# A change to a kernel

A Trainium2 kernel in raw Bass. Each change is traced through the code before it is run; then its result is given, and at the end why.

## The inputs

From the reference program:

~~~python
kernel_name = 'mk_flamingo_gated_d2_seqx_r4_414dc5'
~~~

The reference program's inputs, by name, type and shape:

~~~text
x: float32 [8, 112, 256]
ctx_768: float32 [8, 375, 192]
g_xattn: float32 [2]
g_ffn: float32 [2]
L0_xattn_Wq: float32 [256, 256]
L0_xattn_bq: float32 [256]
L0_xattn_Wk: float32 [192, 256]
L0_xattn_bk: float32 [256]
L0_xattn_Wv: float32 [192, 256]
L0_xattn_bv: float32 [256]
L0_xattn_Wo: float32 [256, 256]
L0_xattn_bo: float32 [256]
L0_ffn_ln_gamma: float32 [256]
L0_ffn_ln_beta: float32 [256]
L0_ffn_abel_w: float32 [256, 256]
L0_ffn_abel_b: float32 [256]
L0_ffn_moe_gate_w: float32 [256, 8]
L0_ffn_moe_gate_b: float32 [8]
L0_ffn_ew1: float32 [8, 256, 512]
L0_ffn_eb1: float32 [8, 512]
L0_ffn_ew2: float32 [8, 512, 256]
L0_ffn_eb2: float32 [8, 256]
L0_ffn_gens: float32 [3, 256, 256]
L0_ffn_gc_w: float32 [512, 1]
L0_ffn_gc_b: float32 [1]
L1_xattn_Wq: float32 [256, 1024]
L1_xattn_Wk: float32 [192, 1024]
L1_xattn_Wv: float32 [192, 1024]
L1_xattn_Wo: float32 [1024, 256]
L1_xattn_bo: float32 [256]
L1_xattn_q_down: float32 [256, 32]
L1_xattn_q_up: float32 [32, 1024]
L1_xattn_q_alpha: float32 [1]
L1_xattn_k_down: float32 [192, 32]
L1_xattn_k_up: float32 [32, 1024]
L1_xattn_k_alpha: float32 [1]
L1_xattn_v_down: float32 [192, 32]
L1_xattn_v_up: float32 [32, 1024]
L1_xattn_v_alpha: float32 [1]
L1_xattn_o_down: float32 [1024, 32]
L1_xattn_o_up: float32 [32, 256]
L1_xattn_o_alpha: float32 [1]
L1_xattn_Wk_ipa: float32 [192, 1024]
L1_xattn_Wv_ipa: float32 [192, 1024]
L1_ffn_Wg_s: float32 [512, 256]
L1_ffn_Wu_s: float32 [512, 256]
L1_ffn_Wd_s: float32 [256, 512]
L1_ffn_Wg: float32 [8, 512, 256]
L1_ffn_Wu: float32 [8, 512, 256]
L1_ffn_Wd: float32 [8, 256, 512]
L1_ffn_Wr: float32 [8, 256]
L1_ffn_rb: float32 [8]
~~~

## The kernel

This version passes the check below. Parts that the changes do not touch are left out, as marked.

~~~python
from contextlib import ExitStack
import concourse.bass as bass
from concourse import mybir
F32 = mybir.dt.float32
F16 = mybir.dt.float16
U32 = mybir.dt.uint32
ALU = mybir.AluOpType
ACT = mybir.ActivationFunctionType
AX = mybir.AxisListType
B, S, C = 8, 112, 256
KV, CKV = 375, 192
H = 16
K2 = CKV - 128
CHUNK = 125
NCH = KV // CHUNK
T = B * S
HT = T // 2
E = 8
FF = 512
NM = FF // 128
WS = 64.0
CLAMP = 10000.0
EPS = 1e-5
IPA = 4
ORG = KV - IPA
RANK = 32
HS = 16.0
OS = 16.0
SQ, DEG = 2, 8
# ... lines 30 to 32 left out
for _n, _l in (("bq", C), ("bo0", C), ("abel_b", C), ("gate_b", E), ("bo1", C), ("rb", E)):
    ROW[_n] = (_at, _l)
    _at += _l
ROWS = _at
PA0 = {"Wq": (0, C), "Wo": (2 * C, C), "abel": (4 * C, C), "gate": (6 * C, E), "router1": (6 * C + 2 * E, E)}
# ... lines 38 to 43 stand in the diff
LN_SMALL = 7
class Layer:
    def __init__(self, index, dim):
        self.index, self.dim = index, dim
        self.width = H * dim
# ... lines 49 to 62 left out
        if index == 0:
            at = {0: 0, 1: 3, 2: 5, 3: 7, 4: 9, 5: 11}
            out_at = {0: 5, 1: 8}
        else:
            at = {n: min(15, n) for n in range(len(self.front))}
            out_at = {0: 4, 1: 5, 2: 11}
        self.steps = [[] for _ in range(H)]
        for n, u in enumerate(self.front):
            self.steps[at[n]].append(("front", u))
        for n, u in enumerate(self.out):
            self.steps[out_at[n]].append(("out", u))
    def units(self, kinds):
        n, found = 0, []
        for h in range(H):
            for kind, u in self.steps[h]:
                if kind in kinds:
                    found.append((h, kind, u, n))
# ... lines 80 to 83 left out
def build(nc, a, out):
    ctx = ExitStack()
    with ctx:
# ... lines 87 to 92 left out
        ZA = sb("Z", [128, B, C])
        Z = ZA[0:S]
# ... lines 95 to 100 left out
        W1 = sb("W1", [128, 2, 8 * 1024], F16)
# ... lines 102 to 107 left out
        SC = flat[0:S, 768:768 + 2 * KV].rearrange("p (a n) -> p a n", a=2)
        OB = flat[0:S, 1536:1536 + 1024]
        PT = flat[0:CHUNK, 2560:2560 + 2 * NCH * S].bitcast(F16)\
# ... lines 111 to 127 left out
        lora_s = sb("lora_s", [128, 4])
# ... lines 129 to 141 left out
        gam = sb("gam", [S, 4, C])
        b1 = sb("b1", [128, E, NM])
        bcur = sb("bcur", [128, 2, NM])
        KI = sb("KI", [128, 2, 8, B * IPA], F16)
# ... lines 146 to 150 left out
        pb = [ctx.enter_context(nc.psum_tensor(f"pb{i}", [128, 512], F32)) for i in range(8)]
        SB_, TB_, OBK, GB = pb[0:2], pb[2:4], pb[4:6], pb[6:8]
        wdB = ZA[:, :, :].rearrange("p b c -> p (b c)")[:, 0:2 * T].rearrange("p (a n) -> p a n", a=2)
        wd_dram = [nc.dram_tensor(f"wd_scratch{l}", [E, 2, HT], F32).ap() for l in range(2)]
        vi_dram = nc.dram_tensor("vi_scratch", [B * IPA, 2, 1024], F16).ap()
        kT = [[KT[:, (2 * p + q) * 3000:(2 * p + q + 1) * 3000].rearrange("p (t k) -> p t k", t=8)
               for q in range(2)] for p in range(2)]
        MW = KT[:, :].rearrange("p (u q n) -> p u q n", u=2, q=2)
# ... lines 159 to 165 stand in the diff
        RT = KF[:, 2, :].rearrange("p (q g k n) -> p q g k n", q=2, g=3, k=2)
        RF = KF[:, 3, :].bitcast(F32).rearrange("p (g k n) -> p g k n", g=3, k=2)
        eyes = qflat[:, 0:(DEG - 1) * 128].rearrange("p (t n) -> p t n", n=128)
        eye = sg[:, :, :].rearrange("p a b -> p (a b)")[:, 0:512]
        def w0(name, q, k):
# ... lines 171 to 177 left out
        names = """x_in small_in ident_set const_set ones_set below_set
            tanh_done lora_scale
            chunk_lora_mm chunk_added chunk_hi chunk_lo
            ln_stats ln_aggr ln_small ln_sqrt ln_norm ln_tmm ln_thi ln_tlo
            ipa_mm ipa_hi ipa_lo ipa_stored ipa_ctx ffn mix halves0 halves1""".split()
        s = {n: sem(n) for n in names}
        s["chunk_in"] = [sem(f"chunk_in{i}") for i in range(STAGES)]
        for L in range(2):
# ... lines 186 to 188 left out
            for n in """m_in0 m_in1 m_hi m_lo u_mm u_act u_wt u_hf u_hi u_lo d_mm wd_mm wd_act wd_lo wd_out
                    w_in0 w_in1 moved rt_mm rt_lg rt_m8 rt_i8 rt_sm rt_wd rt_act f_mm f_act f_dve""".split():
                s[f"{n}_{L}"] = sem(f"{n}_{L}")
# ... lines 192 to 194 left out
        LD = VF[0:3 * RANK, 0:DOWN_N + UP_N]
        LO, at = {}, 0
        for factor, length in (("qd", C), ("kd", 256), ("vd", 256), ("od", 1024),
                               ("qu", 1024), ("ku", 1024), ("vu", 1024), ("ou", C)):
            LO[factor] = at
            at += length
        def lo_(name, c0, n):
            return LD[:, LO[name] + c0:LO[name] + c0 + n]
        chunks0 = [
            (128, PA0_N, a["pa0"], W0[:, 0, :], W0[:, 1, :], []),
            (128, 6 * C, a["kv0"], WKV0[:, 0:3, :].rearrange("p a n -> p (a n)"),
             [(slice(0, 128), 0, 2 * C, WKV0[:, 3, :]),
              (slice(K2, 128), 2 * C, 2 * C, WKV0[K2:128, 1, :]),
              (slice(K2 + 32, K2 + 33), 4 * C, 2 * C, WKV0[K2 + 32:K2 + 33, 2, :])], []),
            (1, ROWS, a["rows"], RW[:, 0, :], RW[:, 1, :], []),
            (E, C, a["eb2"], eb2[:, 0, :], eb2[:, 1, :], []),
        ]
        for k in range(2):
            for g in range(2):
                c0, c1 = g * 4 * KV, (g + 1) * 4 * KV
                low = slice(0, K2 if k else 128)
                chunks0.append((128, 4 * KV, a["ctxT"][k, :, c0:c1], cT[:, 0, k, c0:c1],
                                [(low, 0, 4 * KV, cT[low, 1, k, c0:c1])], []))
        half = UP_N // 2
        lora_cols = [(0, DOWN_N), (DOWN_N, half), (DOWN_N + half, half)]
        LORA_CHUNKS = len(lora_cols)
        chunks1 = []
        for j, (c0, w) in enumerate(lora_cols):
            rows = slice(2 * RANK, 3 * RANK) if j == 0 else slice(RANK, 2 * RANK)
            chunks1.append((3 * RANK, w, a["lora"][:, c0:c0 + w], LD[:, c0:c0 + w],
                            [(rows, 0, w, LD[rows, c0:c0 + w])], []))
        def context_cut(dst, j):
            hi = dst[:, 0, j * 2048:(j + 1) * 2048]
            return hi, [(slice(0, 128), 0, 1024, dst[:, 1, j * 2048:j * 2048 + 1024]),
                        (slice(K2, 128), 1024, 1024, hi[K2:128, 1024:2048])]
# ... lines 230 to 242 stand in the diff
        chunks = chunks0 + chunks1
        lora_before = [sum(len(c[5]) for c in chunks[:n]) for n in range(len(chunks) + 1)]
        def staged(n, c0, w):
            o = (n % STAGES) * CHUNK_N + c0
            return flat[0:chunks[n][0], o:o + w]
        def chunks_sync(sp, first, last):
            for n in range(first, last):
                if n >= STAGES:
                    sp.wait_ge(s["chunk_lo"], n - STAGES + 1)
# ... lines 252 to 300 stand in the diff
            st_, ag_, sm_, nn_ = s["ln_stats"], s["ln_aggr"], s["ln_small"], s["ln_norm"]
            if r:
                dve.wait_ge(nn_, B * r)
            for b in range(B):
                dve.bn_stats(stats[:, b, :], src[:, b, :]).then_inc(st_, 1)
# ... lines 306 to 310 left out
            dve.tensor_scalar(lnc[:, 0, :], mv[:, :, 1], EPS, None, ALU.add).then_inc(sm_, 1)
# ... lines 312 to 318 left out
            dve.tensor_scalar(lnc[:, 5, :], lnc[:, 4, :], -0.5, 1.5, ALU.mult, ALU.add).then_inc(sm_, 1)
# ... lines 320 to 322 left out
            for b in range(B):
                dve.tensor_scalar(dst[:, b, :], src[:, b, :], mv[:, b, 0:1], lnc[:, 6, b:b + 1],
                                  ALU.subtract, ALU.mult).then_inc(nn_, 1)
# ... lines 326 to 329 left out
        def turn_tensor(pe, r, src):
            for n, (k, g) in enumerate(GROUPS):
# ... lines 332 to 334 left out
                for j in range(4):
                    mm = pe.transpose(GB[i % 2][:, j * S:(j + 1) * S], src[:, 4 * g + j, k * 128:(k + 1) * 128],
                                      identf[0:S, 0:S])
                mm.then_inc(s["ln_tmm"], 1)
# ... lines 339 to 354 left out
        def counts(L):
            F, U = len(L.front), len(L.front) + len(L.out)
# ... lines 357 to 359 left out
        def unit_numbers(L, where, bv, bs):
# ... lines 361 to 369 left out
            found, done = [], 0
# ... lines 371 to 374 left out
        def prologue_units(L):
            found, done = [], 0
# ... lines 377 to 380 left out
        def tail_units(L):
            F, U, hiF, hiU = counts(L)
            n0, h0 = 2 * F + (B - 2) * U + len(L.out), 2 * hiF + (B - 2) * hiU + (hiU - hiF)
            found, done = [], 0
# ... lines 385 to 388 left out
        def front_done(L, bv, bs, which):
            F, U, _, _ = counts(L)
            last = {"q": len(L.q_units), "k": len(L.q_units) + len(L.k_units),
# ... lines 392 to 401 left out
        def context_products(w, j, cols, tokens):
            if w is WKV0:
                at = [w[:, n, j * C:(j + 1) * C][:, cols] for n in range(4)]
            else:
                first, second = (w[:, q, j * 2048:(j + 1) * 2048] for q in range(2))
                at = [first[:, 0:1024][:, cols], first[:, 1024:2048][:, cols], first[:, 1024:2048][:, cols],
# ... lines 408 to 410 left out
        def attention_tensor(pe, L):
# ... lines 412 to 419 left out
            def unit(kind, u, n, ns, bv, bs, behind=1):
# ... lines 421 to 423 left out
                if u[0] == "q":
                    for t in range(L.qt):
                        i = 0
                        for k in range(2):
                            for qa, qb in PARTS:
                                mm = pe.matmul(bank[:, t * S:(t + 1) * S], wq(qa, k, u[1] * 4 + t),
# ... lines 430 to 432 left out
                        if l == 0:
                            for q in range(2):
                                mm = pe.matmul(bank[:, t * S:(t + 1) * S], row("bq", q)[:, t * 128:(t + 1) * 128],
                                               ones16[:, 0:S], start=False, stop=(q == 1))
                elif u[0] == "k":
                    pairs = context_products(kv, kj, slice(u[1] * 128, (u[1] + 1) * 128),
                                             lambda q, k: cT[:, q, k, bass.ds(bv * KV, L.keys)])
                    for i, (w, c) in enumerate(pairs):
                        mm = pe.matmul(bank[:, 0:L.keys], w, c, start=(i == 0), stop=(i == 4))
                elif u[0] == "v":
# ... lines 443 to 445 left out
                    for i, (w, c) in enumerate(pairs):
                        mm = pe.matmul(bank[0:m, 0:L.vw], c, w, start=(i == 0), stop=(i == 4))
                elif u[0] == "i":
                    pe.wait_ge(g_free, front_done(L, bv, bs, "q"))
                    for h in range(H):
                        dst = bank[0:S, h * 2 * IPA:(h + 1) * 2 * IPA].rearrange("p (q j) -> p q j", q=2)
                        for qa in range(2):
                            mm = pe.matmul(dst, qz[:, bs % 2, qa, h, :], KI[:, :, h // 2, bass.ds(bv * IPA, IPA)],
                                           start=(qa == 0), stop=(qa == 1))
                elif u[0] == "t":
                    if u[1] == 0:
                        pe.wait_ge(s[f"o_rd{l}"], (bv + 1) * L.groups)
                    for j in range(L.qt):
                        c0 = (u[1] * 4 + j) * 128
                        mm = pe.transpose(bank[:, j * S:(j + 1) * S], OB[:, c0:c0 + 128], identf[0:S, 0:S])
                else:
                    pe.wait_ge(g_free, n - behind + 1)
                    i, last = 0, 3 * L.tiles - 1
# ... lines 464 to 467 left out
                    for q in range(2):
                        mm = pe.matmul(bank[0:S, 0:C], (os16 if l else ones16)[:, 0:S], row(f"bo{l}", q), start=False, stop=(q == 1))
                mm.then_inc(g_mm, 1)
            def scores(bv, bs, h):
# ... lines 472 to 478 left out
                for n, (qa, qb) in enumerate(PARTS):
                    mm = pe.matmul(SB_[st % 2][0:S, 0:L.keys], qz[:, bs % 2, qa, h, :],
                                   kT[bs % 2][qb][:, h // L.per_tile, 0:L.keys], start=(n == 0), stop=(n == 2))
                mm.then_inc(s[f"s_mm{l}"], 1)
            def turn(i, st):
# ... lines 484 to 486 left out
                for c in range(NCH):
                    mm = pe.transpose(TB_[st % 2][0:CHUNK, c * S:(c + 1) * S],
                                      P_[:, st % 2, c * CHUNK:(c + 1) * CHUNK], identf[0:S, 0:S])
                mm.then_inc(s[f"t_mm{l}"], 1)
            def weigh(bv, bs, h):
# ... lines 492 to 500 left out
                for c in range(NCH):
                    for qa in range(2):
                        mm = pe.matmul(psum_out(L, gs, h), PT[:, st % 2, qa, c, :],
# ... lines 504 to 506 left out
            def batch(where, bv, bs):
                todo = unit_numbers(L, where, bv, bs)
                at = {u: ns for _, kind, u, n, ns, _ in todo if kind == "out"}
# ... lines 510 to 543 left out
        def attention_scalar(act, L):
            l = L.index
            g_mm, g_hi = s[f"g_mm{l}"], s[f"g_hi{l}"]
            def unit(kind, u, n, ns, bv, bs):
# ... lines 548 to 560 left out
                elif u[0] == "k":
                    act.activation(kT[bs % 2][0][:, u[1], 0:L.keys], bank[:, 0:L.keys], ACT.Copy,
                                   scale=1.0 / WS).then_inc(g_hi, 1)
# ... lines 564 to 572 left out
            def exps(bv, bs, h):
# ... lines 574 to 579 left out
                src = SC[:, st % 2, :] if l == 0 else SB_[st % 2][0:S, 0:L.keys]
                act.activation(P_[:, st % 2, 0:L.keys], src, ACT.Exp, bias=nm[:, st % 4:st % 4 + 1],
                               scale=1.0 if l else -1.0,
# ... lines 583 to 905 left out
        SUM = [pb[4:6], pb[6:8]]
        def experts_tensor(pe, l, n, stage="rest"):
            def work(kind, ev, es, half):
                if kind == "up":
# ... lines 910 to 912 left out
                    for m in range(NM):
                        for part in range(1 + l):
# ... lines 915 to 918 left out
                            for k in range(2):
                                for qa, qb in PARTS:
                                    c = up_col(l, part, k, m)
                                    mm = pe.matmul(banks[m % len(banks)][:, 0:HT], MW[:, es % 2, qa, c:c + 128],
# ... lines 923 to 928 left out
                elif kind == "down":
                    pe.wait_ge(s[f"u_lo_{l}"], (ev * 2 + half + 1) * NM)
                    for c in range(2):
                        i, last = 0, 3 * NM - 1
                        for k in range(NM):
                            for qa, qb in PARTS:
                                c0 = up_col(l, 2, k, 0) + c * 128
                                mm = pe.matmul(SUM[half][c][:, 0:HT], MW[:, es % 2, qa, c0:c0 + 128],
# ... lines 937 to 940 left out
                    mm.then_inc(s[f"d_mm_{l}"], 1)
            experts(n, work, stage, pe)
        MN = [2048, 3072]
        def experts_scalar(act, l, n, stage):
            def work(kind, ev, es, half):
                if kind == "cut":
                    c = slice(0, 1024) if half == 0 else slice(1024, MN[l])
                    act.wait_ge(s[f"m_in{es % 2}_{l}"], (ev + 2 - es % 2) * 8)
# ... lines 949 to 952 left out
                elif kind == "up":
                    u0, us = (ev * 2 + half) * NM, (es * 2 + half) * NM
                    for m in range(NM):
                        act.wait_ge(s[f"u_mm_{l}"], u0 + m + 1)
                        if us + m >= HB:
                            act.wait_ge(s[f"u_hf_{l}"] if l else s[f"u_lo_{l}"], u0 + m - HB + 1)
# ... lines 959 to 968 left out
        def experts_vector(dve, l, n, stage):
            def work(kind, ev, es, half):
# ... lines 971 to 978 left out
                elif kind == "up":
                    u0, us = (ev * 2 + half) * NM, (es * 2 + half) * NM
                    for m in range(NM):
# ... lines 982 to 988 left out
                        if l == 1:
                            if ns >= HB:
                                dve.wait_ge(s["u_lo_1"], n_ - HB + 1)
# ... lines 992 to 997 left out
                        dve.tensor_copy(HTt[:, half, 0, m, :], hf[:, m % HB, :]).then_inc(s[f"u_hi_{l}"], 1)
                        dve.wait_ge(s[f"u_hi_{l}"], n_ + 1)
                        dve.tensor_tensor(HTt[:, half, 1, m, :], hf[:, m % HB, :], HTt[:, half, 0, m, :],
                                          ALU.subtract).then_inc(s[f"u_lo_{l}"], 1)
# ... lines 1002 to 1007 left out
        def experts_gpsimd(pool, l, n):
            def work(kind, ev, es, half):
                if kind != "up" or es < l:
                    return
                if half == 0:
                    pool.wait_ge(s[f"w_in{es % 2}_{l}"], (ev + 2 - es % 2) * 8 if l == 0 else (ev + es % 2) * 8)
# ... lines 1014 to 1020 left out
        def experts_sync(sp, l, n):
            def weights(e):
                if e >= 2:
                    sp.wait_ge(s[f"u_lo_{l}"], (e - 1) * 2 * NM)
                sp.dma_start(wdB[:, e % 2, :], wd_dram[l][e - l:e - l + 1, :, :].rearrange("a g n -> a (g n)")[0, :]
                             .partition_broadcast(128)).then_inc(s[f"w_in{e % 2}_{l}"], 16)
            for e in range(n):
# ... lines 1028 to 1035 left out
                sp.dma_start(ST[:, e % 2, 0:MN[l]], a[f"moe{l}"][e, :, :]).then_inc(s[f"m_in{e % 2}_{l}"], 16)
                if e >= 2:
                    weights(e)
        def weights_tensor(pe, l):
            pe.wait_ge(s[f"rt_wd_{l}"], 1)
            for g in range(2):
                for j in range(4):
                    mm = pe.transpose(pb[4 + g][0:E, j * S:(j + 1) * S], wd[:, 4 * g + j, :], identf[0:S, 0:S])
                mm.then_inc(s[f"wd_mm_{l}"], 1)
# ... lines 1045 to 1049 left out
        def abel_tensor(pe):
            for b in range(B):
# ... lines 1052 to 1061 left out
                for q in range(2):
                    mm = pe.matmul(GB[b % 2][0:S, 0:C], ones16[:, 0:S], row("abel_b", q), start=False, stop=(q == 1))
                mm.then_inc(s["f_mm_0"], 1)
        def abel_scalar(act):
            for b in range(B):
# ... lines 1067 to 1069 left out
                act.activation(AB[:, b, :], GB[b % 2][0:S, 0:C], ACT.Gelu, scale=1.0 / WS).then_inc(s["f_act_0"], 1)
            act.wait_ge(s["wd_act_0"], 2)
            act.activation(wdT[:, 0, :], wdf[:, :, :].rearrange("p g n -> p (g n)"), ACT.Copy).then_inc(s["wd_act_0"], 1)
# ... lines 1073 to 1091 left out
        def moved_scalar(act):
            act.wait_ge(s["d_mm_0"], 2 * E)
            for k, g in GROUPS:
                act.activation(xT[:, 0, k, g * HT:(g + 1) * HT], SUM[g][k][:, 0:HT], ACT.Copy, scale=1.0 / (WS * HS))\
                   .then_inc(s["ln_thi"], 1)
        def moved_vector(dve):
            for n, (k, g) in enumerate(GROUPS):
                dve.wait_ge(s["ln_thi"], 8 + n + 1)
                dve.scalar_tensor_tensor(xT[:, 1, k, g * HT:(g + 1) * HT], SUM[g][k][:, 0:HT], 1.0 / (WS * HS),
                                         xT[:, 0, k, g * HT:(g + 1) * HT], ALU.mult, ALU.subtract)\
                   .then_inc(s["ln_tlo"], 1)
        RES = flat[:, 0:4 * HT].rearrange("p (g k n) -> p g k n", g=2, k=2)
        def result_vector(dve, g):
            dve.wait_ge(s["d_mm_1"], 2 * E + g + 1)
            for k in range(2):
                dve.tensor_scalar(RES[:, g, k, :], SUM[g][k][:, 0:HT], 1.0 / (WS * HS), None, ALU.mult)\
                   .then_inc(s["moved_1"], 1)
        def result_tensor(pe, g):
# ... lines 1110 to 1112 left out
            for j in range(2):
                for b in range(2):
                    for k in range(2):
                        mm = pe.transpose(pb[2 * g + j][0:S, b * C + k * 128:b * C + (k + 1) * 128],
                                          RES[:, g, k, (2 * j + b) * S:(2 * j + b + 1) * S], identf[:, :])
                mm.then_inc(s["f_mm_1"], 1)
        def result_add_vector(dve, g):
            for j in range(2):
                dve.wait_ge(s["f_mm_1"], 2 * g + j + 1)
                xb = X[:, 4 * g + 2 * j:4 * g + 2 * j + 2, :].rearrange("p b c -> p (b c)")
                dve.scalar_tensor_tensor(xb, pb[2 * g + j][0:S, 0:2 * C], tg[:, 3:4], xb, ALU.mult, ALU.add)\
                   .then_inc(s["ffn"], 1)
        EU = []
        for t in range(DEG - 1, 0, -1):
            EU += [("horner", g, t) for g in range(3)]
        for _ in range(SQ):
# ... lines 1129 to 1134 stand in the diff
        def expm_tensor(pe):
            pe.wait_ge(s["e_lo"], 4)
            pe.wait_ge(s["e_f"], 6)
            for n, (kind, g, t) in enumerate(EU):
                bank = pb[n % 3]
# ... lines 1140 to 1143 left out
                if kind == "turn":
                    last = [i for i, k in enumerate(KEPT) if k < n and EU[k][1] == g][-1]
                    pe.wait_ge(s["e_f"], 6 + last + 1)
                    for c in range(2):
                        for m in range(2):
                            mm = pe.transpose(bank[:, c * 256 + m * 128:c * 256 + (m + 1) * 128],
                                              RF[:, g, m, c * 128:(c + 1) * 128], identf[:, :])
                else:
                    left = BT if kind == "horner" else RT
                    right = 2 if kind == "pair" else g
                    for m in range(2):
                        i = 0
                        for k in range(2):
                            if kind == "horner" and k == 1:
                                c0 = m * 256 + m * 128
                                pe.matmul(bank[:, c0:c0 + 128], eyes[:, 0, :], eyes[:, t - 1, :],
                                          start=False, stop=False)
                            for qa, qb in PARTS:
                                mm = pe.matmul(bank[:, m * 256:(m + 1) * 256], left[:, qa, g, k, m * 128:(m + 1) * 128],
# ... lines 1163 to 1168 stand in the diff
            act.activation(BT[:, 0, :, :, :].rearrange("p g k n -> p g (k n)"), flatg[:, 0, :, :], ACT.Copy,
                           scale=WS / 2 ** SQ).then_inc(s["e_hi"], 1)
            for g in range(3):
                act.wait_ge(s["e_f"], 2 + g + 1)
                act.activation(R16[:, 0, g, :, :], RF[:, g, :, :], ACT.Copy).then_inc(s["e_hi"], 1)
            for n, (kind, g, t) in enumerate(EU):
                act.wait_ge(s["e_mm"], n + 1)
# ... lines 1176 to 1181 stand in the diff
            for k in range(2):
                x = dve.tensor_scalar(eye[:, k * 256 + k * 128:k * 256 + (k + 1) * 128], identf[:, :], WS, None, ALU.mult)
            x.then_inc(s["e_f"], 1)
            dve.wait_ge(s["e_f"], 2)
            dve.wait_ge(s["e_in"], 32)
            for g in range(3):
                dve.scalar_tensor_tensor(RF[:, g, :, :].rearrange("p k n -> p (k n)"), flatg[:, 1, g, :],
                                         WS / 2 ** SQ / DEG, eye, ALU.mult, ALU.add).then_inc(s["e_f"], 1)
            for t in range(1, DEG):
                x = dve.tensor_scalar(eyes[:, t - 1, :], identf[:, :], WS * t, None, ALU.mult)
            x.then_inc(s["e_f"], 1)
            dve.wait_ge(s["e_hi"], 1)
            dve.scalar_tensor_tensor(BT[:, 1, :, :, :].rearrange("p g k n -> p g (k n)"), flatg[:, 0, :, :],
                                     WS / 2 ** SQ, BT[:, 0, :, :, :].rearrange("p g k n -> p g (k n)"),
                                     ALU.mult, ALU.subtract).then_inc(s["e_lo"], 1)
            for g in range(3):
                dve.wait_ge(s["e_hi"], 2 + g)
                dve.tensor_tensor(R16[:, 1, g, :, :], RF[:, g, :, :], R16[:, 0, g, :, :], ALU.subtract)\
                   .then_inc(s["e_lo"], 1)
            for n, (kind, g, t) in enumerate(EU):
                src = pb[n % 3][:, :].rearrange("p (k n) -> p k n", k=2)
                r = 2 if kind == "pair" else g
                dve.wait_ge(s["e_hi"], 4 + n + 1)
                if n in KEPT:
                    dve.wait_ge(s["e_lo"], 4 + n - 2)
                    dve.tensor_scalar(RF[:, g, :, :], src, unit_scale(n), None, ALU.mult).then_inc(s["e_f"], 1)
# ... lines 1208 to 1213 stand in the diff
            for b in range(B):
                if b >= 2:
                    pe.wait_ge(s["f_dve_0"], b - 1)
                i = 0
                for k in range(2):
                    for qa, qb in PARTS:
                        mm = pe.matmul(GB[b % 2][0:S, 0:C], xT[:, qa, k, b * S:(b + 1) * S], R16[:, qb, 2, k, :],
                                       start=(i == 0), stop=(i == 5))
                        i += 1
                mm.then_inc(s["f_mm_0"], 1)
        def gate_abel_vector(dve):
            dve.tensor_tensor(gam[:, 2, :], gam[:, 2, :], gam[:, 3, :], ALU.add).then_inc(s["mix"], 1)
            dve.wait_ge(s["mix"], 1)
            dve.wait_ge(s["f_act_0"], B)
            for b in range(B):
                if b >= HB:
                    dve.wait_ge(s["mix"], 1 + b - HB + 1)
                dve.tensor_tensor_reduce(sg[0:S, b % HB, 0:C], AB[:, b, :], gam[:, 2, :], 1.0, 0.0, ALU.mult,
                                         ALU.add, zz[:, 0, b:b + 1]).then_inc(s["mix"], 1)
        def residual_abel_vector(dve):
            dve.tensor_tensor(Y[:, :, :], Y[:, :, :], AB[:, :, :], ALU.add).then_inc(s["mix"], 1)
            dve.wait_ge(s["mix"], B + 2)
            dve.scalar_tensor_tensor(X[:, :, :].rearrange("p b c -> p (b c)"), Y[:, :, :].rearrange("p b c -> p (b c)"),
                                     tg[:, 1:2], X[:, :, :].rearrange("p b c -> p (b c)"), ALU.mult, ALU.add)\
               .then_inc(s["mix"], 1)
            dve.wait_ge(s["mix"], B + 3)
        def mix_scalar(act):
            act.wait_ge(s["mix"], 2 * B + 4)
            act.activation(zz[:, 1, :], zz[:, 0, :], ACT.Sigmoid, bias=gc_b[:, 0:1], scale=1.0)\
               .then_inc(s["f_act_0"], 1)
        def mix_vector(dve):
# ... lines 1245 to 1251 stand in the diff
                dve.scalar_tensor_tensor(Z[:, b, :], GB[b % 2][0:S, 0:C], 1.0 / WS, AB[:, b, :], ALU.mult,
                                         ALU.subtract).then_inc(s["f_dve_0"], 1)
                if b >= 1:
                    gate(b - 1)
            gate(B - 1)
            dve.wait_ge(s["mix"], done + B)
            dve.tensor_tensor(zz[:, 0, :], zz[:, 0, :], zz[:, 2, :], ALU.add).then_inc(s["mix"], 1)
            dve.wait_ge(s["f_act_0"], B + 1)
            dve.tensor_scalar(zz[:, 2, :], zz[:, 1, :], tg[:, 1:2], None, ALU.mult).then_inc(s["mix"], 1)
            dve.wait_ge(s["mix"], done + B + 2)
            for b in range(B):
                dve.scalar_tensor_tensor(X[:, b, :], Z[:, b, :], zz[:, 2, b:b + 1], X[:, b, :], ALU.mult,
                                         ALU.add).then_inc(s["ffn"], 1)
        FFN0 = 2 + B
# ... lines 1266 to 1269 left out
        def _(sp):
            sp.dma_start(X[:, :, :], a["x"].rearrange("b s c -> s b c")).then_inc(s["x_in"], 16)
            sp.dma_start(tg[:, :], a["gates"].partition_broadcast(S)).then_inc(s["small_in"], 16)
            sp.dma_start(lora_s[:, :], a["alphas"].partition_broadcast(128)).then_inc(s["small_in"], 16)
            sp.dma_start(gam[:, :, :], a["vecs"].partition_broadcast(S)).then_inc(s["small_in"], 16)
            sp.dma_start(b1[:, :, :], a["eb1"]).then_inc(s["small_in"], 16)
            sp.dma_start(gc_b[:, :], a["gc_b"].partition_broadcast(S)).then_inc(s["small_in"], 16)
            chunks_sync(sp, 0, NC0)
# ... lines 1278 to 1283 left out
            if PHASES >= 3:
                sp.wait_ge(s["e_f"], 5)
                sp.wait_ge(s["e_lo"], 1)
                sp.wait_ge(s["chunk_lo"], NC0)
                chunks_sync(sp, NC0, NC1)
                sp.wait_ge(s["ipa_lo"], 3)
                for q, part in enumerate((vi_sb, vi_sb2)):
                    sp.dma_start(vi_dram[:, q, :], part).then_inc(s["ipa_stored"], 16)
# ... lines 1292 to 1298 left out
            if PHASES == 2:
                sp.wait_ge(s["ffn"], FFN0)
            if PHASES == 3:
                sp.wait_ge(s["g_free1"], G_ALL[1])
            if PHASES == 4:
                sp.wait_ge(s["ffn"], FFN0 + 4)
# ... lines 1305 to 1307 left out
        def _(pool):
# ... lines 1309 to 1330 left out
            if PHASES >= 3:
                pool.wait_ge(s["ffn"], FFN0)
# ... lines 1333 to 1337 left out
        def _(act):
# ... lines 1339 to 1341 left out
            chunks_scalar(act, 0, NC0)
            turn_scalar(act, 0)
            attention_scalar(act, layers[0])
            if PHASES >= 2:
                norm_scalar(act, 1)
                norm_scalar(act, 2)
                experts_scalar(act, 0, E, "first")
                turn_scalar(act, 1)
                router_scalar(act, 0)
                abel_scalar(act)
                experts_scalar(act, 0, E, "rest")
                moved_scalar(act)
# ... lines 1354 to 1365 stand in the diff
            if PHASES >= 4:
                norm_scalar(act, 4)
                experts_scalar(act, 1, E + 1, "first")
                turn_scalar(act, 4)
# ... lines 1370 to 1372 left out
        def _(dve):
# ... lines 1374 to 1378 left out
            chunks_vector(dve, 0, NC0)
            turn_vector(dve, 0)
            dve.wait_ge(s["tanh_done"], 1)
            dve.tensor_scalar(tgs[:, 0:1], tg[:, 0:1], 1.0 / WS, None, ALU.mult).then_inc(s["lora_scale"], 1)
            dve.tensor_scalar(tgs[:, 1:2], tg[:, 2:3], 1.0 / (WS * OS), None, ALU.mult).then_inc(s["lora_scale"], 1)
            dve.tensor_scalar(lora_s[:, :], lora_s[:, :], 1.0 / (RANK * WS * WS), None, ALU.mult)\
               .then_inc(s["lora_scale"], 1)
            dve.wait_ge(s["lora_scale"], 3)
            attention_vector(dve, layers[0])
            if PHASES >= 2:
                dve.wait_ge(s["g_free0"], G_ALL[0])
                norm_vector(dve, 1, X, Y)
                norm_vector(dve, 2, Y, Z)
                dve.wait_ge(s["ln_norm"], 3 * B)
                dve.tensor_tensor(Z[:, :, :], Z[:, :, :], bc(gam[:, 0:1, :], [S, B, C]), ALU.mult).then_inc(s["ffn"], 1)
                dve.wait_ge(s["ffn"], 1)
                dve.tensor_tensor(Z[:, :, :], Z[:, :, :], bc(gam[:, 1:2, :], [S, B, C]), ALU.add).then_inc(s["ffn"], 1)
                turn_vector(dve, 1)
                dve.wait_ge(s["ident_set"], 6)
                experts_vector(dve, 0, E, "first")
                router_vector(dve, 0)
                biases_vector(dve)
                experts_vector(dve, 0, E, "rest")
                moved_vector(dve)
                expm_vector(dve)
                mix_vector(dve)
# ... lines 1405 to 1418 stand in the diff
            if PHASES >= 4:
                dve.wait_ge(s["g_free1"], G_ALL[1])
                norm_vector(dve, 4, X, Y)
                turn_vector(dve, 4)
                experts_vector(dve, 1, E + 1, "first")
# ... lines 1424 to 1429 left out
        def _(pe):
# ... lines 1431 to 1434 left out
            pe.wait_ge(s["chunk_lo"], NC0)
# ... lines 1436 to 1438 left out
            if PHASES >= 2:
                pe.wait_ge(s["ffn"], 2)
                turn_tensor(pe, 1, Z)
                router_tensor(pe, 0, 8)
                abel_tensor(pe)
                experts_tensor(pe, 0, E)
                expm_tensor(pe)
                mix_tensor(pe, 12)
            if PHASES >= 3:
# ... lines 1448 to 1455 stand in the diff
                pe.wait_ge(s["ln_tlo"], 16)
                pe.wait_ge(s["ipa_lo"], 3)
                pe.wait_ge(s["const_set"], 1)
                attention_tensor(pe, layers[1])
# ... lines 1460 to 1466 left out
def _layout(inputs, np):
    i = {k: np.asarray(v) for k, v in inputs.items()}
    f = np.float32
    def tiles(w, rows):
        n = w.shape[0] // rows
        return w.reshape(n, rows, -1).transpose(1, 0, 2).reshape(rows, -1)
# ... lines 1473 to 1483 left out
    out = {
# ... lines 1485 to 1489 left out
        "rows": np.concatenate([i["L0_xattn_bq"], i["L0_xattn_bo"], i["L0_ffn_abel_b"], i["L0_ffn_moe_gate_b"],
# ... lines 1491 to 1506 left out
        "lora": np.tile(np.concatenate([down(n) for n in "qkvo"] +
# ... lines 1508 to 1529 left out
~~~

## The check

Each version is built for the chip and then run in the instruction-level simulator with its race detector on. The run must end, and the outputs must be finite and agree with the reference within bounds. A version can fail by a data race, a semaphore race, a deadlock, NaN or inf, wrong values, a read of memory that it has not written, or a refusal by the build. The simulator fills memory that was never written with NaN and refuses most reads of bytes that still belong to an earlier tile.

## Change 1, to the kernel above

~~~diff
--- before.py
+++ after.py
@@ -38,6 +38,7 @@
 PA0_N = 6 * C + 4 * E
 STAGE_N = 3072
 NORM_LAG = (3, 3)
+FIRST_BETWEEN = 3
 HB = 4
 DOWN_N, UP_N = C + 2 * 256 + 1024, 3 * 1024 + C
 STAGES, CHUNK_N = 3, 2048
@@ -159,7 +160,7 @@
         VF = V[:, :, :, :, :].rearrange("p a b c d -> p (a b c d)")
         HTt = VF[:, 0:2 * 2 * NM * HT].rearrange("p (u q m n) -> p u q m n", u=2, q=2, m=NM)
         AB = VF[0:S, 7168:7168 + 2 * B * C].bitcast(F32).rearrange("p (b c) -> p b c", b=B)
-        junk = VF[0:S, 0:2 * B * C].bitcast(F32).rearrange("p (b c) -> p b c", b=B)
+        junk = VF[0:S, 7168 - 2 * HB * C:7168].bitcast(F32).rearrange("p (b c) -> p b c", b=HB)
         KF = KT[:, :].rearrange("p (u n) -> p u n", u=4)
         BT = KF[:, 0, :].rearrange("p (q g k n) -> p q g k n", q=2, g=3, k=2)
         R16 = KF[:, 1, :].rearrange("p (q g k n) -> p q g k n", q=2, g=3, k=2)
@@ -230,13 +231,14 @@
         for name, j, kk, cols, dn, up in [("q", 0, 256, 1024, "qd", "qu"), ("k", 1, 256, 1024, "kd", "ku"),
                                           ("v", 2, 256, 1024, "vd", "vu"), ("o", 3, 1024, C, "od", "ou")]:
             lora = []
-            for kt in range(kk // 128):
-                for c0 in range(0, cols, 512):
-                    w = min(512, cols)
-                    lora.append((kt * cols + c0, w, 128, lo_(dn, kt * 128, 128), lo_(up, c0, w), j))
+            w = min(512, cols)
+            parts = [(kt * cols + c0, lo_(dn, kt * 128, 128), lo_(up, c0, w))
+                     for kt in range(kk // 128) for c0 in range(0, cols, w)]
+            for n in range(0, len(parts), 512 // w):
+                lora.append((parts[n][0], w, parts[n:n + 512 // w], j))
             hi = W1[:, 0, j * 2048:(j + 1) * 2048]
             hi, lo = context_cut(W1, j) if name in "kv" else \
-                (hi, [(slice(0, 128), 0, 2048, W1[:, 1, j * 2048:(j + 1) * 2048])])
+                (hi, [(slice(0, 128), c, 1024, W1[:, 1, j * 2048 + c:j * 2048 + c + 1024]) for c in (0, 1024)])
             chunks1.append((128, 2048, a["w1" + name], hi, lo, lora))
         for j, name in enumerate(("ki", "vi")):
             chunks1.append((128, 2048, a["w1" + name], *context_cut(WI1, j), []))
@@ -252,49 +254,51 @@
                 sp.dma_start(staged(n, 0, chunks[n][1]), chunks[n][2]).then_inc(s["chunk_in"][n % STAGES], 16)
         def chunk_arrived(eng, n):
             eng.wait_ge(s["chunk_in"][n % STAGES], 16 * (n // STAGES + 1))
-        def chunks_tensor(pe, first, last):
+        def lora_product(pe, n, j):
+            c0, w, parts, _ = chunks[n][5][j]
+            k = lora_before[n] + j
+            if k == 0:
+                pe.wait_ge(s["chunk_lo"], len(chunks0) + LORA_CHUNKS)
+            if k >= 2:
+                pe.wait_ge(s["chunk_added"], k - 1)
+            for at, dn, up in parts:
+                mm = pe.matmul(GB[k % 2][:, at - c0:at - c0 + w], dn, up, start=True, stop=True)
+            mm.then_inc(s["chunk_lora_mm"], 1)
+        def lora_add(dve, n, j):
+            c0, w, parts, which = chunks[n][5][j]
+            k = lora_before[n] + j
+            if j == 0:
+                chunk_arrived(dve, n)
+            if k == 0:
+                dve.wait_ge(s["lora_scale"], 3)
+            dve.wait_ge(s["chunk_lora_mm"], k + 1)
+            dve.scalar_tensor_tensor(staged(n, c0, 512), GB[k % 2][:, :], lora_s[:, which:which + 1],
+                                     staged(n, c0, 512), ALU.mult, ALU.add).then_inc(s["chunk_added"], 1)
+        def cut_hi(act, n):
+            rows, cols, src, hi, lo, lora = chunks[n]
+            chunk_arrived(act, n)
+            if lora:
+                act.wait_ge(s["chunk_added"], lora_before[n + 1])
+            act.activation(hi, staged(n, 0, cols), ACT.Copy,
+                           scale=WS if n not in plain else 1.0).then_inc(s["chunk_hi"], 1)
+        def lo_pieces(n):
+            rows, cols, src, hi, lo, lora = chunks[n]
+            return lo if isinstance(lo, list) else [(slice(0, rows), 0, cols, lo)]
+        def cut_lo(dve, n, j):
+            part, c0, w, dst = lo_pieces(n)[j]
+            if j == 0:
+                dve.wait_ge(s["chunk_hi"], n + 1)
+            x = dve.scalar_tensor_tensor(dst, staged(n, c0, w)[part], WS if n not in plain else 1.0,
+                                         chunks[n][3][part, c0:c0 + w], ALU.mult, ALU.subtract)
+            if j == len(lo_pieces(n)) - 1:
+                x.then_inc(s["chunk_lo"], 1)
+        def chunks_vector(dve, first, last):
             for n in range(first, last):
-                for j, (c0, w, rows, dn, up, _) in enumerate(chunks[n][5]):
-                    k = lora_before[n] + j
-                    if j == 0 and k == 0:
-                        pe.wait_ge(s["chunk_lo"], len(chunks0) + LORA_CHUNKS)
-                    if k >= 2:
-                        pe.wait_ge(s["chunk_added"], k - 1)
-                    pe.matmul(GB[k % 2][0:rows, 0:w], dn, up, start=True, stop=True)\
-                      .then_inc(s["chunk_lora_mm"], 1)
-        def chunks_vector(dve, first, last):
-            def adds(n):
-                rows, lora = chunks[n][0], chunks[n][5]
-                for j, (c0, w, r, dn, up, which) in enumerate(lora):
-                    k = lora_before[n] + j
-                    if j == 0:
-                        chunk_arrived(dve, n)
-                    if k == 0:
-                        dve.wait_ge(s["lora_scale"], 3)
-                    dve.wait_ge(s["chunk_lora_mm"], k + 1)
-                    dve.scalar_tensor_tensor(staged(n, c0, w), GB[k % 2][0:rows, 0:w], lora_s[0:rows, which:which + 1],
-                                             staged(n, c0, w), ALU.mult, ALU.add).then_inc(s["chunk_added"], 1)
-            def cut(n):
-                rows, cols, src, hi, lo, lora = chunks[n]
-                dve.wait_ge(s["chunk_hi"], n + 1)
-                for part, c0, w, dst in lo if isinstance(lo, list) else [(slice(0, rows), 0, cols, lo)]:
-                    x = dve.scalar_tensor_tensor(dst, staged(n, c0, w)[part], WS if n not in plain else 1.0,
-                                                 hi[part, c0:c0 + w], ALU.mult, ALU.subtract)
-                x.then_inc(s["chunk_lo"], 1)
-            for n in range(first, last):
-                if n == first or (chunks[n][5] and not chunks[n - 1][5]):
-                    adds(n)
-                if n + 1 < last and chunks[n][5]:
-                    adds(n + 1)
-                cut(n)
+                for j in range(len(lo_pieces(n))):
+                    cut_lo(dve, n, j)
         def chunks_scalar(act, first, last):
             for n in range(first, last):
-                rows, cols, src, hi, lo, lora = chunks[n]
-                chunk_arrived(act, n)
-                if lora:
-                    act.wait_ge(s["chunk_added"], lora_before[n + 1])
-                act.activation(hi, staged(n, 0, cols), ACT.Copy,
-                               scale=WS if n not in plain else 1.0).then_inc(s["chunk_hi"], 1)
+                cut_hi(act, n)
         plain = set(range(4, 8))
         NC0, NC1 = len(chunks0), len(chunks)
         def norm_vector(dve, r, src, dst):
@@ -1129,6 +1133,23 @@
             EU += [("turn", g, 0) for g in range(3)] + [("square", g, 0) for g in range(3)]
         EU += [("turn", 0, 0), ("turn", 1, 0), ("pair", 1, 0), ("pair", 0, 0)]
         KEPT = [n for n, (kind, g, t) in enumerate(EU) if kind == "square" or (kind == "horner" and t == 1)]
+        F0 = len(chunks0)
+        W1ST, W1END = F0 + LORA_CHUNKS, F0 + LORA_CHUNKS + 4
+        order = [("cut", n, j) for n in range(F0, W1ST) for j in range(len(lo_pieces(n)))]
+        order += [("add", W1ST, j) for j in range(4)]
+        for n in range(W1ST, W1END):
+            adds = [("add", n + 1, j) for j in range(len(chunks[n + 1][5]))]
+            order += adds[0:2] + [("cut", n, 0)] + adds[2:4] + [("cut", n, 1)]
+        BETWEEN = {"tensor": {}, "scalar": {}, "vector": {}}
+        for place, (what, n, j) in enumerate(order, FIRST_BETWEEN):
+            BETWEEN["vector"].setdefault(place, []).append((what, n, j))
+            if what == "add":
+                BETWEEN["tensor"].setdefault(place - 1, []).append((n, j))
+                if j == len(chunks[n][5]) - 1:
+                    BETWEEN["scalar"].setdefault(place + 1, []).append(n)
+        for n in range(F0, W1ST):
+            BETWEEN["scalar"].setdefault(FIRST_BETWEEN - 3 + n - F0, []).append(n)
+        assert FIRST_BETWEEN + len(order) <= len(EU)
         def unit_scale(n):
             kind, g, t = EU[n]
             return {"horner": 1.0 / (WS * max(t, 1)), "turn": 1.0}.get(kind, 1.0 / WS)
@@ -1163,6 +1184,8 @@
                                                R16[:, qb, right, k, :], start=(i == 0), stop=(i == 5))
                                 i += 1
                 mm.then_inc(s["e_mm"], 1)
+                for chunk, j in BETWEEN["tensor"].get(n, []):
+                    lora_product(pe, chunk, j)
         flatg = ST[:, :, 0:3 * 512].rearrange("p a (g n) -> p a g n", g=3)
         def expm_scalar(act):
             act.wait_ge(s["e_in"], 32)
@@ -1176,6 +1199,8 @@
                 act.activation((RT if kind == "turn" else R16)[:, 0, 2 if kind == "pair" else g, :, :],
                                pb[n % 3][:, :].rearrange("p (k n) -> p k n", k=2), ACT.Copy, scale=unit_scale(n))\
                    .then_inc(s["e_hi"], 1)
+                for chunk in BETWEEN["scalar"].get(n, []):
+                    cut_hi(act, chunk)
         def expm_vector(dve):
             dve.memset(eye, 0.0).then_inc(s["e_f"], 1)
             dve.wait_ge(s["e_f"], 1)
@@ -1208,6 +1233,8 @@
                 part = (RT if kind == "turn" else R16)[:, :, r, :, :]
                 dve.scalar_tensor_tensor(part[:, 1, :, :], src, unit_scale(n), part[:, 0, :, :], ALU.mult,
                                          ALU.subtract).then_inc(s["e_lo"], 1)
+                for what, chunk, j in BETWEEN["vector"].get(n, []):
+                    (lora_add if what == "add" else cut_lo)(dve, chunk, j)
         def mix_tensor(pe, turned):
             pe.wait_ge(s["ln_tlo"], turned)
             pe.wait_ge(s["e_lo"], 4 + len(EU))
@@ -1245,7 +1272,9 @@
             done = B + 3
             def gate(b):
                 dve.wait_ge(s["f_dve_0"], b + 1)
-                dve.tensor_tensor_reduce(junk[:, b, :], Z[:, b, :], gam[:, 3, :], 1.0, 0.0, ALU.mult,
+                if b >= HB:
+                    dve.wait_ge(s["mix"], done + b - HB + 1)
+                dve.tensor_tensor_reduce(junk[:, b % HB, :], Z[:, b, :], gam[:, 3, :], 1.0, 0.0, ALU.mult,
                                          ALU.add, zz[:, 2, b:b + 1]).then_inc(s["mix"], 1)
             for b in range(B):
                 dve.wait_ge(s["f_mm_0"], B + b + 1)
@@ -1354,12 +1383,9 @@
                 expm_scalar(act)
                 mix_scalar(act)
             if PHASES >= 3:
-                act.wait_ge(s["ffn"], FFN0)
-                chunks_scalar(act, NC0, NC0 + 2)
                 norm_scalar(act, 3)
-                chunks_scalar(act, NC0 + 2, NC0 + LORA_CHUNKS)
                 turn_scalar(act, 3)
-                chunks_scalar(act, NC0 + LORA_CHUNKS, NC1)
+                chunks_scalar(act, W1END, NC1)
                 ipa_scalar(act)
                 act.wait_ge(s["const_set"], 1)
                 attention_scalar(act, layers[1])
@@ -1405,14 +1431,13 @@
             if PHASES >= 3:
                 dve.wait_ge(s["ffn"], FFN0)
                 norm_vector(dve, 3, X, Y)
-                chunks_vector(dve, NC0, NC0 + LORA_CHUNKS)
                 turn_vector(dve, 3)
                 dve.wait_ge(s["below_set"], 2)
                 for q in range(2):
                     for k in range(2):
                         dve.tensor_copy(ci_sb[:, q, k, :].rearrange("p (b n) -> p b n", b=B), cI[q][k])\
                            .then_inc(s["ipa_ctx"], 1)
-                chunks_vector(dve, NC0 + LORA_CHUNKS, NC1)
+                chunks_vector(dve, W1END, NC1)
                 ipa_vector(dve)
                 dve.wait_ge(s["const_set"], 1)
                 attention_vector(dve, layers[1])
@@ -1448,8 +1473,6 @@
                 pe.wait_ge(s["ln_norm"], 4 * B)
                 turn_tensor(pe, 3, Y)
                 pe.wait_ge(s["ln_tlo"], 16)
-                chunks_tensor(pe, NC0, NC1)
-                pe.wait_ge(s["chunk_added"], lora_before[NC1])
                 pe.wait_ge(s["chunk_lo"], NC1)
                 pe.wait_ge(s["ipa_ctx"], 4)
                 ipa_tensor(pe)
~~~

### Trace

1. The hunks, in order.
   - `FIRST_BETWEEN = 3` is new.
   - `junk` moves to `VF[0:S, 7168 - 2*HB*C:7168]` with HB slots.
   - LoRA lists are regrouped into 512-wide pieces, and q/o lows are split into two 1024 pieces (W1).
   - `lora_product`, `lora_add`, `cut_hi` and `cut_lo` replace the bodies of the chunk loops (GB banks pb6/pb7, `chunk_added`, `chunk_hi`, `chunk_lo`, `chunk_lora_mm`).
   - `BETWEEN` schedules them; `expm_tensor`, `expm_scalar` and `expm_vector` call them.
   - `gate` gains a `mix` wait.
   - Layer-1 chunk calls start at `W1END`; ACT loses its `ffn` wait, and PE loses `chunks_tensor` and a `chunk_added` wait.

2. Does `junk` collide with the early-loaded LD? DOWN_N = 256+512+1024 = 1792 and UP_N = 3328, so LD is VF columns 0..5120. `junk` starts at 7168-2048 = 5120 and ends at 7168, where AB begins. The three are disjoint. HTt (2·2·4·448 = 7168 columns) covers LD and junk, but `moved_scalar` waits `d_mm_0 >= 2*E` before ACT reaches expm, so PE has finished reading HTt when ACT writes LD. DVE's later writes wait on ACT's `chunk_hi` or come after `moved_vector` has waited on `ln_thi`.

3. Is slot reuse in `junk` ordered? `done` = 11. gate(0) raises `mix` to 12; gate(4) waits 11+4-4+1 = 12 and gate(7) waits 15, which is gate(3)'s count. Slot b%4 is free each time. The totals consumed later (`done + B`, `2*B + 4`) keep one increment per gate.

4. Regrouped LoRA. q, k, v: w = 512, four parts, one per group, at 0, 512, 1024, 1536. o: w = 256, eight parts, two per group, again four groups at those starts; offsets `at - c0` are 0 and 256. So `lora_add`'s 512-wide read of the bank is fully written. Does the second `start=True` spoil the first half? The Trainium skill, PSUM page, says `first_mm` clears bits, not data, and each product here is one matmul that nothing adds to. The first half keeps its data. Output is 128 rows because `dn` has 128 columns, matching `GB[k % 2][:, :]` and staged rows of 128.

5. Chunk numbers: chunks0 has 4+4 = 8, so F0 = 8, LD chunks are 8, 9, 10, W1ST = 11, W1END = 15, NC1 = 17. `order` holds 3 cuts, 4 adds, three blocks of 6 (n = 11, 12, 13), and for n = 14 only two cuts, as chunk 15 has no LoRA: 27 entries, places 3..29. EU has 21 horner plus squarings plus 4; with the 6 entries per round visible, 37. The assertion 30 <= 37 holds. `lo_pieces` gives two for chunks 11..14, so both cut entries exist and the last increments `chunk_lo`.

6. Start of the loop: could ACT block for ever on chunk 8? `cut_hi(8)` sits after unit 0 and waits `chunk_in[2] >= 48`. SP issues it after `e_f >= 5`, `e_lo >= 1` and `chunk_lo >= 8`. Those come from DVE before its unit loop (memset 1, eye 2, three RF writes 5; BT low 1), needing `e_in` and ACT's pre-loop `e_hi`. These waits also cover the old contents read through `flatg`. SP's hidden lines before this stay in their old order. No cycle.

7. DVE cuts 8, 9, 10 at places 3, 4, 5, giving `chunk_lo` 11. PE product 0 sits after unit 5 and waits 11. DVE place 5 needs `e_hi` 10, ACT needs `e_mm` 6, and PE has already issued unit 5. DVE add 0 at place 6 needs product 0. Chunk 11's DMA needs `chunk_lo >= 9`, met at place 3. It closes.

8. A middle trip: product k goes at the add's place minus one and waits `chunk_added >= k-1`, add k-2, which stands at least two places before add k. DVE reaches that place with units PE has already issued. Chunk 11's last add is place 9, ACT cuts at 10 with `chunk_added >= 4`, DVE's low cut is place 12. Chunk 12: add 14, ACT 15, cut 18. Chunk 13: add 20, ACT 21, cut 24.

9. Last trip: chunk 14's DMA needs `chunk_lo >= 12`, reached at place 15; its adds are places 22, 23, 25, 26; ACT cuts after unit 27; DVE cuts at 28 and 29. ACT's order 8..14 agrees with the `chunk_hi >= n+1` waits. No deadlock in the printed waits.

10. Same-engine data on DVE: add writes staged bytes, cut_lo reads them. `chunk_added` gates ACT, and `chunk_hi` gates the cut, so a semaphore chain lies between. For k/v, piece 1 reads and writes `hi[64:128, 1024:2048]` in place; piece 0 reads only 0..1024 of hi. Both inputs start at the same partition slice, so no quadrant mismatch arises.

11. PSUM: expm uses `pb[n % 3]`, banks 0..2; products use banks 6 and 7. Bank 6/7 readers in `moved_scalar` and `moved_vector` precede the DVE cuts and ACT cuts behind `chunk_lo >= 11`. Does `mix_tensor` overwrite GB while an add reads it? It waits `e_lo >= 4 + len(EU)`, set at unit 36; the last add is place 26, earlier on DVE. A bank conflict is excluded.

12. Could staging DMAs for 14, 15, 16 hit live memory during mix? They use the same three `flat` slots that chunks 8..10 already occupied over that span; each waits for `chunk_lo` n-2, the previous reader of that slot. Chunk 15 needs 13, chunk 16 needs 14.

13. W1 is written earlier now. It is its own allocation, and its printed uses are layer 1's chunk cuts. Aliases in left-out lines cannot be seen, and nothing printed puts expm or mix data there.

14. Removed waits: ACT's `ffn >= FFN0` guarded the old junk and LD overlap, now disjoint. Chunks 15 and 16 are still cut after `turn_scalar(act, 3)`. PE's removed `chunk_added` total is implied by the kept `chunk_lo >= NC1`, since cuts follow adds. `turn_tensor(pe, 3, Y)` waits `ln_norm >= 4*B`, after DVE's mix reads of GB.

15. Operands: the new ops are f16 matmuls to fp32 PSUM, and DVE ops with at most one PSUM input. Names `n`, `j`, `w` rebound in build scope precede functions that take their own. Weighing all this, no step left a fault open. The riskiest access is LD written inside expm beside junk and the old HTt, closed by the 5120 boundary and `act.wait_ge(s["d_mm_0"], 2 * E)`. The forecast is a pass, with doubt only for aliases in lines left out.

Verdict before the run: it passes the check (chance of passing: 83 in 100).

### Result

The version passed the check.

## Why change 1 passed

A near version deadlocked:

~~~text
DeadlockException: Deadlock detected!
simulate(): machine quiescent with 45 timeline(s) still parked — deadlock:
  core 0 I-128: parked on SemWait { wait: SyncWait { sync_type: semaphore, id: 122, ant_name: Some("ipa_lo"), wait_mode: sem_ge_imm, wait_value: Some(3), wait_reg: None }, receive_overhead_ns: 0 }
  core 0 I-1669: parked on SemWait { wait: SyncWait { sync_type: semaphore, id: 236, ant_name: Some("e_mm"), wait_mode: sem_ge_imm, wait_value: Some(33), wait_reg: None }, receive_overhead_ns: 8 }
[cut]
~~~

From that version to this one:

~~~diff
--- before.py
+++ after.py
@@ -232,8 +232,9 @@
                                           ("v", 2, 256, 1024, "vd", "vu"), ("o", 3, 1024, C, "od", "ou")]:
             lora = []
-            for kt in range(kk // 128):
-                for c0 in range(0, cols, 512):
-                    w = min(512, cols)
-                    lora.append((kt * cols + c0, w, 128, lo_(dn, kt * 128, 128), lo_(up, c0, w), j))
+            w = min(512, cols)
+            parts = [(kt * cols + c0, lo_(dn, kt * 128, 128), lo_(up, c0, w))
+                     for kt in range(kk // 128) for c0 in range(0, cols, w)]
+            for n in range(0, len(parts), 512 // w):
+                lora.append((parts[n][0], w, parts[n:n + 512 // w], j))
             hi = W1[:, 0, j * 2048:(j + 1) * 2048]
             hi, lo = context_cut(W1, j) if name in "kv" else \
@@ -255,5 +256,5 @@
             eng.wait_ge(s["chunk_in"][n % STAGES], 16 * (n // STAGES + 1))
         def lora_product(pe, n, j):
-            c0, w, rows, dn, up, _ = chunks[n][5][j]
+            c0, w, parts, _ = chunks[n][5][j]
             k = lora_before[n] + j
             if k == 0:
@@ -261,7 +262,9 @@
             if k >= 2:
                 pe.wait_ge(s["chunk_added"], k - 1)
-            pe.matmul(GB[k % 2][0:rows, 0:w], dn, up, start=True, stop=True).then_inc(s["chunk_lora_mm"], 1)
+            for at, dn, up in parts:
+                mm = pe.matmul(GB[k % 2][:, at - c0:at - c0 + w], dn, up, start=True, stop=True)
+            mm.then_inc(s["chunk_lora_mm"], 1)
         def lora_add(dve, n, j):
-            c0, w, rows, dn, up, which = chunks[n][5][j]
+            c0, w, parts, which = chunks[n][5][j]
             k = lora_before[n] + j
             if j == 0:
@@ -270,6 +273,6 @@
                 dve.wait_ge(s["lora_scale"], 3)
             dve.wait_ge(s["chunk_lora_mm"], k + 1)
-            dve.scalar_tensor_tensor(staged(n, c0, w), GB[k % 2][0:rows, 0:w], lora_s[0:rows, which:which + 1],
-                                     staged(n, c0, w), ALU.mult, ALU.add).then_inc(s["chunk_added"], 1)
+            dve.scalar_tensor_tensor(staged(n, c0, 512), GB[k % 2][:, :], lora_s[:, which:which + 1],
+                                     staged(n, c0, 512), ALU.mult, ALU.add).then_inc(s["chunk_added"], 1)
         def cut_hi(act, n):
             rows, cols, src, hi, lo, lora = chunks[n]
~~~

The fixed schedule could most easily have lost an add. `order` takes only `adds[0:2]` and `adds[2:4]` per chunk, and ACT's cut is placed only where `j == len(chunks[n][5]) - 1`. Both drop something as soon as a chunk has more than four adds. The line `for n in range(0, len(parts), 512 // w)` keeps chunk 14 within that limit (o, w = 256): eight parts, two per group, four groups.

The near version kept eight entries for chunk 14. Adds 4..7 were never scheduled, j = 7 never came up, and ACT had no cut of chunk 14, since `chunks_scalar` restarts at `W1END` = 15. `order` still had 27 entries, so the assertion held.

After unit 28 DVE reaches `cut_lo` of chunk 14 and waits for `chunk_hi` 15, which stops at 14. DVE thus never finishes unit 29 (a turn), on which unit 32 (square, g = 2, same bank `n % 3`) depends. PE finishes units 0..31, `e_mm` stays 32, and ACT's wait for unit 32 is the parked `e_mm` >= 33. The parked `ipa_lo` >= 3 is likely SP, downstream. The message does not show DVE's wait; it follows from the code. The deciding rule comes from the code: a wait is met only if the increment it counts is issued.

The trace in hindsight. Steps 4, 5 and 9 decided it: four groups for o, two cuts, adds of chunk 14 at places 22, 23, 25, 26, ACT's cut after unit 27, DVE's cuts at 28 and 29. All recount correctly, though the limit of four adds per chunk was never stated as a condition. Step 13 and the last sentence of step 15 rested on aliases in left-out lines, and step 6 on hidden SP lines. The pass settles those doubts for the simulator, but not for the chip (not run there).

To carry over. When work is interleaved by a hand-sliced schedule, count each list against the slices and check that the item which triggers another engine's step is actually scheduled. A bound on the schedule's length does not catch a dropped item.
